# A change to a kernel

A Trainium2 kernel in Tile for eight cores. Each change is traced through the code before it is run; then its result is given, and at the end why.

## The inputs

From the reference program:

~~~python
kernel_name = 'mk_seq_postln_d1_jaxref_r4_3b8f8a'
~~~

The reference program's inputs, by name, type and shape, before any split over the cores:

~~~text
L0_attn_hidden_states: bfloat16 [8, 512, 512]
L0_attn_in_proj_w: bfloat16 [2048, 512]
L0_attn_conv_w: bfloat16 [1024, 4]
L0_attn_conv_b: bfloat16 [1024]
L0_attn_x_proj_w: bfloat16 [64, 1024]
L0_attn_dt_proj_w: bfloat16 [1024, 32]
L0_attn_dt_proj_b: bfloat16 [1024]
L0_attn_A_log: bfloat16 [1024, 16]
L0_attn_D: bfloat16 [1024]
L0_attn_out_proj_w: bfloat16 [512, 1024]
L0_ffn_gate_w: bfloat16 [8, 512]
L0_ffn_expert_w: bfloat16 [8, 512, 512]
L0_ffn_expert_b: bfloat16 [8, 512]
~~~

## The kernel

This version passes the check below.

~~~python
from concourse import mybir
import concourse.bass as bass
F32 = mybir.dt.float32
BF = mybir.dt.bfloat16
FH = mybir.dt.float16
AF = mybir.ActivationFunctionType
ALU = mybir.AluOpType
AX = ("core_a", "core_b", "hbm")
T = 128
NCH = 4
M = 8
NS = 16
NG = NCH * M * 4
def input_shard_spec():
    return {
        "L0_attn_hidden_states": (AX, None, None),
        "L0_ffn_expert_w": (AX, None, None),
        "L0_attn_out_proj_w": (None, AX),
    }
def kernel(tc, ins, outs):
    nc = tc.nc
    PS = bass.MemoryType.PSUM
    g = {k.split("_", 2)[2] if k.startswith("L0_attn") or k.startswith("L0_ffn") else k: v for k, v in ins.items()}
    hid, w_in, conv_w, conv_b = g["hidden_states"], g["in_proj_w"], g["conv_w"], g["conv_b"]
    w_x, w_dt, b_dt, A_log, D_, w_o = g["x_proj_w"], g["dt_proj_w"], g["dt_proj_b"], g["A_log"], g["D"], g["out_proj_w"]
    gate_w, ew, eb = g["gate_w"], g["expert_w"], g["expert_b"]
    out = outs[0]
    groups = [list(range(8))]
    from contextlib import ExitStack
    with ExitStack() as st:
        pool = lambda name, bufs, **k: st.enter_context(tc.tile_pool(name=name, bufs=bufs, **k))
        cst = pool("cst", 1)
        stg = pool("stg", 2)
        wk = pool("wk", 2)
        wk1 = pool("wk1", 1)
        wk3 = pool("wk3", 3)
        dr = pool("dr", 2, space=bass.MemoryType.DRAM)
        pA = pool("pA", 2, space=PS)
        pB = pool("pB", 2, space=PS)
        pY = pool("pY", 1, space=PS)
        pM = pool("pM", 3, space=PS)
        st.enter_context(tc.manual_schedule(engines=None))
        x_sb = cst.tile([128, NCH, 512], BF, name="x_sb")
        ident = cst.tile([128, 128], BF, name="ident")
        identh = cst.tile([128, 128], FH, name="identh")
        ones = cst.tile([128, T], BF, name="ones")
        cw16 = cst.tile([128, M, 5], BF, name="cw16")
        cw = cst.tile([128, M, 5], F32, name="cw")
        smallw = wk.tile([128, 2048], BF, name="h")
        xpn = smallw[:, 0:1024]
        dtn = smallw[:, 1024:2048].rearrange("p (m k) -> p m k", m=M)
        al = cst.tile([128, M, NS], BF, name="al")
        A32 = cst.tile([128, M, NS], F32, name="A32")
        D16 = cst.tile([128, M], BF, name="D16")
        gwn = wk.tile([128, 512], BF, name="te")
        ebp = cst.tile([128, 512], BF, name="ebp")
        bias1 = cst.tile([128, 1], F32, name="bias1")
        g16 = cst.tile([128, 128], BF, name="g16")
        wT = cst.tile([128, 4, 2048], BF, name="wT")
        wall = cst.tile([128, 8, 5, 512], BF, name="wall")
        Dw = cst.tile([128, M, 5, 128], BF, name="Dw")
        DA = cst.tile([128, M, NS, 128], BF, name="DA")
        DD = cst.tile([128, M, 128], BF, name="DD")
        xpT = cst.tile([128, M, 128], BF, name="xpT")
        dtT = cst.tile([128, 1024], BF, name="dtT")
        gwT = cst.tile([128, 4, 128], BF, name="gwT")
        hl = cst.tile([128, M, NS], BF, name="hl")
        NDA = 6
        dAb = [cst.tile([128, 4, T], F32, name=f"dA{i}") for i in range(NDA)]
        py4 = pY.tile([128, 4, T], F32, name="py4")
        wxs = stg.tile([128, 8, 512], BF, name="stg")
        wzs = stg.tile([128, 8, 512], BF, name="stg")
        nc.sync.dma_start(out=x_sb[:, 0, :], in_=hid[0, 0:128, :])
        for i in range(2):
            nc.sync.dma_start(out=wxs[:, 4 * i:4 * i + 4, :], in_=w_in[512 * i:512 * i + 512, :].rearrange("(m p) k -> p m k", p=128))
        nc.scalar.dma_start(out=cw16[:, :, 0:4], in_=conv_w[:, :].rearrange("(m p) k -> p m k", p=128))
        nc.scalar.dma_start(out=cw16[:, :, 4:5], in_=conv_b[:].rearrange("(m p o) -> p m o", p=128, o=1))
        nc.scalar.dma_start(out=al[:], in_=A_log[:, :].rearrange("(m p) n -> p m n", p=128))
        nc.gpsimd.memset(ident[:], 1.0)
        nc.gpsimd.affine_select(out=ident[:], in_=ident[:], pattern=[[-1, 128]], compare_op=ALU.is_equal, fill=0.0, base=0, channel_multiplier=1)
        nc.gpsimd.memset(smallw[:], 0.0)
        nc.gpsimd.memset(bias1[:], 1.0)
        nc.gpsimd.affine_select(out=bias1[:], in_=bias1[:], pattern=[[0, 1]], compare_op=ALU.is_equal, fill=0.0, base=-32, channel_multiplier=1)
        nc.gpsimd.memset(gwn[:], 0.0)
        nc.gpsimd.memset(ones[:], 1.0)
        nc.gpsimd.tensor_copy(identh[:], ident[:])
        for i in range(NDA):
            nc.gpsimd.memset(dAb[i][:, :, 0:1], 0.0)
        nc.scalar.dma_start(out=xpn[0:32, :], in_=w_x[0:32, :])
        nc.scalar.dma_start(out=xpn[64:80, :], in_=w_x[48:64, :])
        nc.scalar.dma_start(out=xpn[96:112, :], in_=w_x[32:48, :])
        nc.scalar.dma_start(out=dtn[:, :, 0:32], in_=w_dt[:, :].rearrange("(m p) k -> p m k", p=128))
        nc.scalar.dma_start(out=dtn[:, :, 32:33], in_=b_dt[:].rearrange("(m p o) -> p m o", p=128, o=1))
        nc.sync.dma_start(out=D16[:], in_=D_[:].rearrange("(m p) -> p m", p=128))
        for i in range(2):
            nc.sync.dma_start(out=wzs[:, 4 * i:4 * i + 4, :], in_=w_in[1024 + 512 * i:1536 + 512 * i, :].rearrange("(m p) k -> p m k", p=128))
        nc.sync.dma_start(out=x_sb[:, 1:4, :], in_=hid[0, 128:512, :].rearrange("(c p) k -> p c k", p=128))
        nc.sync.dma_start(out=gwn[0:8, :], in_=gate_w[:, :])
        alt = [0]
        def pmt(dt=F32, shape=(4, 128)):
            if wide[0]:
                alt[0] = (alt[0] + 1) % 7
                p, nm = [(pM, "pm"), (pA, "pa"), (pM, "pm"), (pB, "pb"), (pM, "pm"), (pA, "pa"), (pB, "pb")][alt[0]]
                return p.tile([128, *shape], dt, name=nm)
            return pM.tile([128, *shape], dt, name="pm")
        wide = [True]
        def acopy(d, s):
            nc.scalar.copy(d, s)
        def vcopy(d, s):
            nc.vector.tensor_copy(d, s)
        def transpose4(dst, srcs, ev, dt=BF):
            p = pmt(dt)
            for j, s in enumerate(srcs):
                nc.tensor.transpose(p[:, j, :], s, (ident if dt == BF else identh)[:])
            ev(dst, p[:])
        def load_exp_ln():
            nc.scalar.add_instruction(mybir.InstLoadActFuncSet(name=nc.get_next_instruction_name(), act_func_set_id=6, engine=mybir.EngineType.Activation))
        def prep_w(half, m, ev):
            src = wzs if half else wxs
            mm = half * 8 + m
            transpose4(wT[:, :, mm * 128:(mm + 1) * 128], [src[:, m, kt * 128:(kt + 1) * 128] for kt in range(4)], ev)
        def prep_Dw(hf):
            for m in range(hf * 4, hf * 4 + 4):
                for k in range(5):
                    nc.vector.tensor_scalar(out=Dw[:, m, k, :], in0=ident[:], scalar1=cw[:, m, k:k + 1], scalar2=None, op0=ALU.mult)
        def prep_xpT(hf, ev):
            transpose4(xpT[:, hf * 4:hf * 4 + 4, :], [xpn[:, (hf * 4 + j) * 128:(hf * 4 + j + 1) * 128] for j in range(4)], ev)
        def prep_dtT(hf, ev):
            transpose4(dtT[:, hf * 512:(hf + 1) * 512].rearrange("p (j d) -> p j d", j=4), [dtn[:, hf * 4 + j, :] for j in range(4)], ev)
        def prep_DA_v(m):
            for n in range(NS):
                nc.vector.tensor_scalar(out=DA[:, m, n, :], in0=ident[:], scalar1=A32[:, m, n:n + 1], scalar2=None, op0=ALU.mult)
        def prep_DA_p(m):
            nc.gpsimd.tensor_tensor(out=DA[:, m], in0=ident[:].unsqueeze(1).to_broadcast([128, NS, 128]),
                                    in1=A32[:, m].unsqueeze(2).to_broadcast([128, NS, 128]), op=ALU.mult)
        def prep_DD():
            nc.gpsimd.tensor_tensor(out=DD[:], in0=ident[:].unsqueeze(1).to_broadcast([128, M, 128]),
                                    in1=D16[:].unsqueeze(2).to_broadcast([128, M, 128]), op=ALU.mult)
        own = {}
        def own_load():
            own["n"] = stg.tile([128, 8, 512], BF, name="stg")
            nc.sync.dma_start(out=own["n"][:, 0:4, :], in_=ew[0].rearrange("(a p) k -> p a k", p=128))
            nc.sync.dma_start(out=own["n"][:, 4, :].rearrange("p (a k) -> p a k", a=4), in_=w_o[:, :].rearrange("(a p) k -> p a k", p=128))
            nc.sync.dma_start(out=ebp[0:8, :], in_=eb[:, :])
            own["t"] = stg.tile([128, 8, 512], BF, name="stg")
        def own_T(i):
            n, t = own["n"], own["t"]
            if i < 4:
                srcs = [n[:, a, i * 128:(i + 1) * 128] for a in range(4)]
            else:
                srcs = [n[:, 4, a * 128:(a + 1) * 128] for a in range(4)]
            transpose4(t[:, i, :].rearrange("p (a o) -> p a o", a=4), srcs, acopy)
        def own_send():
            with tc.collective(replica_groups=groups, shared_outs=[wall[:]], sems=1) as cc:
                (recv,) = cc.sems
                inc = cc.remote_dma_broadcast_einops(wall[:], own["t"][:, 0:5, :], remote_sem=recv, repeat="R p a f -> S p R a f")
                cc.wait_inc(recv, inc, acquire=[wall[:]])
        def prep_gate():
            transpose4(gwT[:], [gwn[:, kt * 128:(kt + 1) * 128] for kt in range(4)], acopy)
        S = [dict() for _ in range(NCH)]
        def pro_xT(c):
            s = S[c]
            s["xT"] = wk1.tile([128, 4, T], BF, name="xT")
            transpose4(s["xT"][:], [x_sb[:, c, kt * 128:(kt + 1) * 128] for kt in range(4)], acopy)
            s["xin"] = wk.tile([128, M, 3 + T], FH, name="xin")
            if c == 0:
                nc.gpsimd.memset(s["xin"][:, :, 0:3], 0.0)
            else:
                nc.gpsimd.tensor_copy(s["xin"][:, :, 0:3], S[c - 1]["xin"][:, :, T:T + 3])
        def mm_w(c, p, j, m):
            for kt in range(4):
                nc.tensor.matmul(p[:, j, :], wT[:, kt, m * 128:(m + 1) * 128], S[c]["xT"][:, kt, :], start=(kt == 0), stop=(kt == 3))
        def pro_in(c, i, ev=acopy):
            s = S[c]
            if i % 2 == 0:
                s["pin"] = pmt()
            p = s["pin"]
            for j in (2 * (i % 2), 2 * (i % 2) + 1):
                mm_w(c, p, j, (i // 2) * 4 + j)
            if i % 2:
                hf = i // 2
                ev(s["xin"][:, hf * 4:hf * 4 + 4, 3:3 + T], p[:])
        def pro_conv(c, i):
            s = S[c]
            if i % 2 == 0:
                s["pc", i // 2] = pmt()
            p = s["pc", i // 2]
            for j in (2 * (i % 2), 2 * (i % 2) + 1):
                m = (i // 2) * 4 + j
                for k in range(4):
                    nc.tensor.matmul(p[:, j, :], Dw[:, m, k, :], s["xin"][:, m, k:k + T], start=(k == 0), stop=False)
                nc.tensor.matmul(p[:, j, :], Dw[:, m, 4, :], ones[:], start=False, stop=True)
        def pro_z(c, i):
            s = S[c]
            if i % 2 == 0:
                s["pz", i // 2] = pmt()
            for j in (2 * (i % 2), 2 * (i % 2) + 1):
                mm_w(c, s["pz", i // 2], j, 8 + (i // 2) * 4 + j)
            if i == 0:
                s["sz"] = wk.tile([128, M, T], FH, name="sz")
            if i % 2:
                hf = i // 2
                acopy(s["sz"][:, hf * 4:hf * 4 + 4, :], s["pz", hf][:])
        def silu_x(c, hf):
            s = S[c]
            if hf == 0:
                s["xc"] = wk.tile([128, M, T], FH, name="xc")
            nc.scalar.activation(s["xc"][:, hf * 4:hf * 4 + 4, :], s["pc", hf][:], AF.Silu)
        def silu_z(c):
            sz = S[c]["sz"]
            nc.scalar.activation(sz[:], sz[:], AF.Silu)
        def pro_silu(c):
            silu_x(c, 0)
            silu_x(c, 1)
            silu_z(c)
            load_exp_ln()
        def pro_xp(c):
            s = S[c]
            xc = s["xc"]
            p = pmt(F32, (512,))
            for m in range(M):
                nc.tensor.matmul(p[:, 0:T], xpT[:, m, :], xc[:, m, :], start=(m == 0), stop=(m == M - 1))
            for m in range(M):
                nc.tensor.matmul(p[:, T:T + NS], xc[:, m, :], xpT[:, m, 96:112], start=(m == 0), stop=(m == M - 1))
            s["dtC"] = wk.tile([128, T], BF, name="dtC")
            nc.scalar.activation(s["dtC"][:], p[:, 0:T], AF.Identity, bias=bias1[:])
            s["BT"] = wk.tile([128, NS], F32, name="BT")
            nc.scalar.copy(s["BT"][:], p[:, T:T + NS])
            cd = dr.tile([NS, T], BF, name="cd")
            nc.sync.dma_start(out=cd[:], in_=s["dtC"][64:80, :])
            s["Cb"] = wk.tile([128, NS, T], BF, name="Cb")
            nc.sync.dma_start(out=s["Cb"][:], in_=cd[:].partition_broadcast(128))
        def pro_Bd(c, q):
            s = S[c]
            if q == 0:
                s["Bd"] = wk.tile([128, NS, T], BF, name="Bd")
            if c == 0:
                for n in range(4 * q, 4 * q + 4):
                    nc.vector.tensor_scalar(out=s["Bd"][:, n, :], in0=ident[:], scalar1=s["BT"][:, n:n + 1], scalar2=None, op0=ALU.mult)
            else:
                nc.gpsimd.tensor_tensor(out=s["Bd"][:, 4 * q:4 * q + 4, :], in0=ident[:].unsqueeze(1).to_broadcast([128, 4, 128]),
                                        in1=s["BT"][:, 4 * q:4 * q + 4].unsqueeze(2).to_broadcast([128, 4, 128]), op=ALU.mult)
        def pro_dt(c, hf):
            s = S[c]
            if hf == 0:
                s["dl"] = wk.tile([128, M, T], BF, name="dl")
            p = pmt()
            for j in range(4):
                m = hf * 4 + j
                nc.tensor.matmul(p[:, j, :], dtT[:, m * 128:(m + 1) * 128], s["dtC"][:], start=True, stop=True)
            a = wk.tile([128, 4, T], F32, name="spa")
            nc.scalar.activation(a[:], p[:], AF.Abs)
            nc.scalar.activation(a[:], a[:], AF.Exp, scale=-1.0)
            nc.scalar.activation(a[:], a[:], AF.Ln, bias=1.0)
            s["spp", hf] = (p, a)
        def pro_sp(c, hf):
            s = S[c]
            p, a = s["spp", hf]
            sl = slice(hf * 4, hf * 4 + 4)
            nc.vector.scalar_tensor_tensor(out=s["dl"][:, sl, :], in0=p[:], scalar=0.0, in1=a[:], op0=ALU.max, op1=ALU.add)
            u = wk.tile([128, 4, T], BF, name="u")
            nc.vector.tensor_tensor(out=u[:], in0=s["dl"][:, sl, :], in1=s["xc"][:, sl, :], op=ALU.mult)
            s["u", hf] = u
        def pro_u(c, hf):
            s = S[c]
            if hf == 0:
                s["uT"] = wk.tile([128, 1024], BF, name="uT")
            transpose4(s["uT"][:, hf * 512:(hf + 1) * 512].rearrange("p (j d) -> p j d", j=4), [s["u", hf][:, j, :] for j in range(4)], acopy)
        def pro_da0(c):
            s = S[c]
            e = wk1.tile([128, M, NS], F32, name="e0")
            nc.gpsimd.tensor_tensor(out=e[:], in0=A32[:], in1=s["dl"][:, :, 0:1].to_broadcast([128, M, NS]), op=ALU.mult)
            s["da0"] = wk1.tile([128, M, NS], F32, name="da0")
            nc.scalar.activation(s["da0"][:], e[:], AF.Exp)
        gt = {}
        def g_pa(G):
            c, m, q = G // 32, (G // 4) % 8, G % 4
            s = S[c]
            pa = pA.tile([128, 4, T], F32, name="pa")
            for j in range(4):
                nc.tensor.matmul(pa[:, j, :], DA[:, m, 4 * q + j, :], s["dl"][:, m, :], start=True, stop=True)
            s["pa", m, q] = pa
        def g_exp(G):
            c, m, q = G // 32, (G // 4) % 8, G % 4
            dA = dAb[G % NDA]
            nc.scalar.activation(dA[:, :, 1:], S[c]["pa", m, q][:, :, 1:], AF.Exp)
        def g_pb(G):
            c, m, q = G // 32, (G // 4) % 8, G % 4
            s = S[c]
            pb = pB.tile([128, 4, T], F32, name="pb")
            nc.tensor.matmul(pb[:].rearrange("p a t -> p (a t)"), s["uT"][:, m * 128:(m + 1) * 128],
                             s["Bd"][:, 4 * q:4 * q + 4, :].rearrange("p a t -> p (a t)"), start=True, stop=(c == 0))
            if c > 0:
                nc.tensor.matmul(pb[:, :, 0], ident[:], gt[c, m][:, 4 * q:4 * q + 4], start=False, stop=True)
            s["pb", m, q] = pb
        def g_gt(c, m):
            if 0 < c < NCH:
                gt[c, m] = wk.tile([128, NS], BF, name="gt")
                nc.gpsimd.tensor_tensor(out=gt[c, m][:], in0=S[c]["da0"][:, m, :], in1=hl[:, m, :], op=ALU.mult)
        def g_scan(G):
            c, m, q = G // 32, (G // 4) % 8, G % 4
            s = S[c]
            if q == 0:
                s["h", m] = wk.tile([128, NS, T], BF, name="h")
            nc.vector.tensor_tensor_scan(s["h", m][:, 4 * q:4 * q + 4, :].rearrange("p a t -> p (a t)"),
                                         dAb[G % NDA][:].rearrange("p a t -> p (a t)"), s["pb", m, q][:].rearrange("p a t -> p (a t)"),
                                         0.0, ALU.mult, ALU.add)
        def g_prod(G):
            c, m, q = G // 32, (G // 4) % 8, G % 4
            s = S[c]
            h = s["h", m]
            pr = wk3.tile([128, 8, T], BF, name="pr")
            k = 4 * (q - 1)
            nc.gpsimd.tensor_tensor(out=pr[:], in0=h[:, k:k + 8, :], in1=s["Cb"][:, k:k + 8, :], op=ALU.mult)
            s["pr", m, q] = pr
            if q == 3 and c + 1 < NCH:
                nc.gpsimd.tensor_copy(hl[:, m, :], h[:, :, T - 1])
        def g_py(G, half):
            c, m, q = G // 32, (G // 4) % 8, G % 4
            s = S[c]
            py = py4[:, m % 4, :]
            if q == 1 and half == 0:
                nc.tensor.matmul(py, DD[:, m, :], s["xc"][:, m, :], start=True, stop=False)
            for j in range(4 * half, 4 * half + 4):
                nc.tensor.matmul(py, ident[:], s["pr", m, q][:, j, :], start=False, stop=(q == 3 and j == 7))
        def g_gate(c, m):
            s = S[c]
            if m == 0:
                s["yg"] = wk1.tile([128, M, T], BF, name="yg")
            nc.vector.tensor_tensor(out=s["yg"][:, m, :], in0=py4[:, m % 4, :], in1=s["sz"][:, m, :], op=ALU.mult)
        def ln_stats(src, eps=1e-5):
            st6 = wk.tile([128, 6], F32, name="st6")
            mv = wk.tile([128, 2], F32, name="mv")
            rs = wk.tile([128, 2], F32, name="rs")
            ve = wk.tile([128, 2], F32, name="ve")
            nc.vector.bn_stats(st6[:], src)
            nc.vector.bn_aggr(mv[:], st6[:])
            nc.vector.tensor_scalar(out=ve[:, 0:1], in0=mv[:, 1:2], scalar1=eps, scalar2=None, op0=ALU.add)
            nc.vector.tensor_scalar(out=ve[:, 1:2], in0=mv[:, 0:1], scalar1=-1.0, scalar2=None, op0=ALU.mult)
            nc.scalar.activation(rs[:, 0:1], ve[:, 0:1], AF.Ln)
            nc.scalar.activation(rs[:, 0:1], rs[:, 0:1], AF.Exp, scale=-0.5)
            nc.scalar.activation(rs[:, 1:2], ve[:, 1:2], AF.Copy, scale=rs[:, 0:1])
            return rs
        def ln_apply(dst, src, rs):
            nc.scalar.activation(dst, src, AF.Identity, bias=rs[:, 1:2], scale=rs[:, 0:1])
        def epi_out(c, i):
            s = S[c]
            if i == 0:
                s["po"] = pmt(F32, (512,))
                nc.tensor.matmul(s["po"][:], ident[:], x_sb[:, c, :], start=True, stop=False)
            for m in ((0, 1), (2, 3, 4), (5, 6, 7))[i]:
                nc.tensor.matmul(s["po"][:], s["yg"][:, m, :], wall[:, m, 4, :], start=False, stop=(m == M - 1))
        def epi_ln1(c):
            s = S[c]
            s["rs1"] = ln_stats(s["po"][:])
            s["x1"] = wk1.tile([128, 512], FH, name="x1")
            ln_apply(s["x1"][:], s["po"][:], s["rs1"])
        def epi_x1T(c):
            s = S[c]
            s["x1T"] = wk1.tile([128, 4, T], FH, name="x1T")
            transpose4(s["x1T"][:], [s["x1"][:, kt * 128:(kt + 1) * 128] for kt in range(4)], acopy, FH)
        def epi_gate1(c):
            s = S[c]
            p = pmt(F32, (512,))
            for kt in range(4):
                nc.tensor.matmul(p[:, 0:8], s["x1T"][:, kt, :], gwT[:, kt, 0:8], start=(kt == 0), stop=(kt == 3))
            lg = wk1.tile([128, 8], F32, name="lg")
            nc.vector.tensor_copy(lg[:], p[:, 0:8])
            t8 = wk1.tile([128, 8], F32, name="t8")
            nc.vector.max(t8[:], lg[:])
            nm = wk1.tile([128, 1], F32, name="nm")
            nc.vector.tensor_scalar(out=nm[:], in0=t8[:, 0:1], scalar1=-1.0, scalar2=None, op0=ALU.mult)
            e8 = wk1.tile([128, 8], F32, name="e8")
            nc.scalar.activation(e8[:], lg[:], AF.Exp, bias=nm[:])
            s["gate"] = (lg, t8, e8)
        def epi_gate2(c):
            s = S[c]
            lg, t8, e8 = s["gate"]
            ge = wk.tile([128, 8], F32, name="ge")
            sm = wk.tile([128, 1], F32, name="sm")
            nc.vector.scalar_tensor_tensor(out=ge[:], in0=lg[:], scalar=t8[:, 1:2], in1=e8[:], op0=ALU.is_ge, op1=ALU.mult, accum_out=sm[:])
            nc.vector.reciprocal(sm[:], sm[:])
            nc.vector.tensor_scalar(out=ge[:], in0=ge[:], scalar1=sm[:], scalar2=None, op0=ALU.mult)
            s["ge"] = ge
            nc.vector.tensor_copy(g16[:, 0:8], ge[:])
        def epi_gate3(c):
            s = S[c]
            pt = pmt(BF)
            nc.tensor.transpose(pt[:, 0, :], g16[:], ident[:])
            s["gT"] = wk1.tile([128, 128], BF, name="gT")
            nc.scalar.copy(s["gT"][:], pt[:, 0, :])
        def epi_moe_mm(c, e):
            s = S[c]
            p = pmt(F32, (512,))
            for kt in range(4):
                nc.tensor.matmul(p[:], s["x1T"][:, kt, :], wall[:, e, kt, :], start=(kt == 0), stop=(kt == 3))
            s["pe", e] = p
        def epi_moe_ev(c, e):
            s = S[c]
            te = wk.tile([128, 512], BF, name="te")
            nc.scalar.activation(te[:], s["pe", e][:], AF.Copy, scale=s["ge"][:, e:e + 1])
            s["te", e] = te
        def epi_moe_pf(c):
            s = S[c]
            s["pf"] = pmt(F32, (512,))
            nc.tensor.matmul(s["pf"][:], identh[:], s["x1"][:], start=True, stop=False)
            nc.tensor.matmul(s["pf"][:], s["gT"][:], ebp[:], start=False, stop=False)
        def epi_moe_acc(c, e):
            s = S[c]
            nc.tensor.matmul(s["pf"][:], ident[:], s["te", e][:], start=False, stop=(e == 7))
        def epi_fin(c):
            s = S[c]
            rs = ln_stats(s["pf"][:])
            s["res"] = wk1.tile([128, 512], BF, name="res")
            ln_apply(s["res"][:], s["pf"][:], rs)
        def epi_send(c):
            s = S[c]
            ev = stg.tile([128, 8, 512], BF, name="stg")
            with tc.collective(replica_groups=groups, shared_outs=[ev[:]], sems=1) as cc:
                (recv,) = cc.sems
                inc = cc.remote_dma_broadcast_einops(ev[:], s["res"][:], remote_sem=recv, repeat="R p f -> S p R f")
                cc.wait_inc(recv, inc, acquire=[ev[:]])
            s["ev"] = ev
        def epi_store(c):
            nc.sync.dma_start(out=out[:, c * 128:(c + 1) * 128, :].rearrange("r p f -> p r f"), in_=S[c]["ev"][:])
        def U(cost, gap, f, *a):
            return (cost, gap, lambda: f(*a))
        def pro_phase1(c):
            L = [U(264, 0, pro_xT, c)]
            L += [U(528, 1 if i == 0 else 0, pro_in, c, i) for i in range(4)]
            L += [U(528, 0, pro_z, c, i) for i in range(4)]
            L += [U(660, 0, pro_conv, c, i) for i in range(4)]
            return L
        def pro_phase2(c):
            A = [U(1100, 1, pro_xp, c), U(264, 1, pro_dt, c, 0), U(0, 1, pro_sp, c, 0), U(264, 0, pro_dt, c, 1), U(0, 1, pro_sp, c, 1), U(0, 0, pro_da0, c)]
            B = [U(0, 0, pro_Bd, c, 0), U(264, 1, pro_u, c, 0), U(0, 0, pro_Bd, c, 1), U(264, 0, pro_u, c, 1), U(0, 0, pro_Bd, c, 2), U(0, 0, pro_Bd, c, 3)]
            return A, B
        def weave(A, B):
            out_ = []
            na, nb = len(A), len(B)
            ib = 0
            for ia, a in enumerate(A):
                out_.append(a)
                while ib * na < (ia + 1) * nb and ib < nb:
                    out_.append(B[ib])
                    ib += 1
            return out_ + B[ib:]
        def moe_units(c):
            L = []
            for e in range(8):
                L.append(U(1060, 0, epi_moe_mm, c, e))
                L.append(U(0, 0, epi_moe_ev, c, e))
                if e == 0:
                    L.append(U(530, 0, epi_moe_pf, c))
                else:
                    L.append(U(264, 0, epi_moe_acc, c, e - 1))
            L.append(U(264, 1, epi_moe_acc, c, 7))
            L.append(U(0, 0, epi_fin, c))
            return L
        def bg_list(c):
            if c == 0:
                L = []
                for m in range(8):
                    L.append(U(264, 0, prep_w, 1, m, acopy))
                L += [U(528, 1 if i == 0 else 0, pro_z, 0, i) for i in range(4)]
                L.append(U(0, "hole3", lambda: [silu_z(0), load_exp_ln()]))
                L.append(U(0, 0, own_load))
                L += pro_phase1(1)
                L.append(U(0, "hole4", pro_silu, 1))
                A, B = pro_phase2(1)
                L += A + weave(B, [U(264, 0, own_T, i) for i in range(5)] + [U(264, 0, prep_gate)])
                L.append(U(0, 0, own_send))
                return L
            e = c - 1
            E1 = [U(800, 0, epi_out, e, 0), U(800, 0, epi_out, e, 1), U(800, 0, epi_out, e, 2), U(0, 1, epi_ln1, e)]
            E2 = [U(264, 2, epi_x1T, e), U(100, 1, epi_gate1, e), U(0, 2, epi_gate2, e), U(60, 1, epi_gate3, e)]
            if c + 1 < NCH:
                P1 = pro_phase1(c + 1)
                L = P1[0:5] + [U(0, "s8", lambda: None)] + E1[0:3] + P1[5:9] + E1[3:] + P1[9:11] + E2[0:1] + P1[11:]
                A, B = pro_phase2(c + 1)
                L += [U(0, "hole4", pro_silu, c + 1)] + weave(A, E2[1:])
                L += weave(moe_units(e), B)
            else:
                L = [U(0, "s8", lambda: None)] + E1 + E2 + moe_units(e)
            L += [U(0, 2, epi_send, e), U(0, 5, epi_store, e)]
            return L
        nc.vector.tensor_copy(cw[:], cw16[:])
        prep_Dw(0)
        pro_xT(0)
        load_exp_ln()
        nc.scalar.activation(A32[:], al[:], AF.Exp)
        nc.gpsimd.tensor_scalar(out=A32[:], in0=A32[:], scalar1=-1.0, scalar2=None, op0=ALU.mult)
        for m in range(3, 6):
            prep_DA_p(m)
        prep_DD()
        for m in range(8):
            prep_w(0, m, acopy if m % 2 else vcopy)
            if m in (3, 5):
                pro_in(0, (m - 3) // 2, acopy)
            if m == 7:
                pro_in(0, 2, acopy)
                pro_in(0, 3, acopy)
        prep_Dw(1)
        prep_xpT(0, vcopy)
        prep_xpT(1, vcopy)
        for i in range(4):
            pro_conv(0, i)
        silu_x(0, 0)
        silu_x(0, 1)
        load_exp_ln()
        prep_dtT(0, vcopy)
        prep_dtT(1, vcopy)
        prep_DA_v(0)
        pro_xp(0)
        pro_dt(0, 0)
        pro_dt(0, 1)
        for q in range(4):
            pro_Bd(0, q)
        pro_sp(0, 0)
        pro_sp(0, 1)
        pro_u(0, 0)
        pro_u(0, 1)
        prep_DA_v(1)
        prep_DA_v(2)
        nc.gpsimd.memset(g16[:], 0.0)
        nc.gpsimd.memset(ebp[:], 0.0)
        for m in range(6, 8):
            prep_DA_p(m)
        wide[0] = False
        LE = NDA - 2
        npa = 0
        exp_done = {-1: 0.0, -2: 0.0}
        act_free = 0.0
        for n in range(2):
            g_pa(n)
            g_exp(n)
            exp_done[n] = 0.0
            npa += 1
        g_pb(0)
        bg = []
        PYL = 4
        GTL = 3
        for G in range(NG + PYL + GTL + 1):
            k = G % 32
            if k == 0 and G < NG:
                assert not bg, len(bg)
                bg = bg_list(G // 32)
                total = sum(u[0] for u in bg)
                nun = len(bg)
                spent, since, done = 0.0, 9, 0
            if G + 1 < NG:
                g_pb(G + 1)
            emitted = 0
            while npa < NG and npa <= G + LE and emitted < 2 and (exp_done[npa - 2] <= G + 0.5 or npa <= G + 1):
                g_pa(npa)
                g_exp(npa)
                act_free = max(act_free, G) + 0.45
                exp_done[npa] = act_free
                npa += 1
                emitted += 1
            if G < NG:
                g_scan(G)
                if G % 2 == 1:
                    g_prod(G)
                if G % 4 == 1 and G + 4 < NG:
                    g_gt((G + 4) // 32, ((G + 4) // 4) % 8)
            for half in range(2):
                P = G - PYL - half
                if P >= 0 and P % 2 == 1 and P < NG:
                    g_py(P, half)
            P = G - PYL - GTL
            if P >= 0 and P % 4 == 0:
                g_gate((P - 1) // 32, ((P - 1) // 4) % 8) if P > 0 else None
            since += 1
            here = 0.0
            last = (k == 31 or G >= NG - 1)
            while bg:
                cost, gap, f = bg[0]
                hole = 0
                if gap == "s8":
                    if k < 8:
                        break
                elif isinstance(gap, str):
                    hole = int(gap[4:])
                elif since < gap and not last:
                    break
                if not last and cost and (spent + cost / 2 > total * (k + 1) / 30.0 or (here and here + cost > 1400)):
                    break
                here += cost
                bg.pop(0)
                f()
                act_free = max(act_free, G) + hole
                spent += cost
                done += 1
                since = 0
        wide[0] = True
        c = NCH - 1
        for i in range(3):
            epi_out(c, i)
        epi_ln1(c)
        epi_x1T(c)
        epi_gate1(c)
        epi_gate2(c)
        for e in range(8):
            epi_moe_mm(c, e)
            if e == 1:
                epi_gate3(c)
                epi_moe_pf(c)
            epi_moe_ev(c, e)
            if e > 1:
                epi_moe_acc(c, e - 1)
            elif e == 1:
                epi_moe_acc(c, 0)
        epi_moe_acc(c, 7)
        epi_fin(c)
        epi_send(c)
        epi_store(c)
~~~

## The check

Each version is built for the chip and then run in the instruction-level simulator with its race detector on. The run must end, and the outputs must be finite and agree with the reference within bounds. A version can fail by a data race, a semaphore race, a deadlock, NaN or inf, wrong values, a read of memory that it has not written, or a refusal by the build. The simulator fills memory that was never written with NaN and refuses most reads of bytes that still belong to an earlier tile. Tile gives a tile its slot at its first write; tiles of one tag take their slots in the order in which the code first writes them, while other ready work may be reordered; a deadlock over slots is found when the kernel is built.

## Change 1, to the kernel above

~~~diff
--- before.py
+++ after.py
@@ -52,7 +52,7 @@
         al = cst.tile([128, M, NS], BF, name="al")
         A32 = cst.tile([128, M, NS], F32, name="A32")
         D16 = cst.tile([128, M], BF, name="D16")
-        gwn = wk.tile([128, 512], BF, name="te")
+        gwn = wk3.tile([128, 512], BF, name="te")
         ebp = cst.tile([128, 512], BF, name="ebp")
         bias1 = cst.tile([128, 1], F32, name="bias1")
         g16 = cst.tile([128, 128], BF, name="g16")
@@ -258,7 +258,7 @@
             p, a = s["spp", hf]
             sl = slice(hf * 4, hf * 4 + 4)
             nc.vector.scalar_tensor_tensor(out=s["dl"][:, sl, :], in0=p[:], scalar=0.0, in1=a[:], op0=ALU.max, op1=ALU.add)
-            u = wk.tile([128, 4, T], BF, name="u")
+            u = wk1.tile([128, 4, T], BF, name="u")
             nc.vector.tensor_tensor(out=u[:], in0=s["dl"][:, sl, :], in1=s["xc"][:, sl, :], op=ALU.mult)
             s["u", hf] = u
         def pro_u(c, hf):
@@ -397,7 +397,7 @@
             s["pe", e] = p
         def epi_moe_ev(c, e):
             s = S[c]
-            te = wk.tile([128, 512], BF, name="te")
+            te = wk3.tile([128, 512], BF, name="te")
             nc.scalar.activation(te[:], s["pe", e][:], AF.Copy, scale=s["ge"][:, e:e + 1])
             s["te", e] = te
         def epi_moe_pf(c):
@@ -424,7 +424,11 @@
         def epi_store(c):
             nc.sync.dma_start(out=out[:, c * 128:(c + 1) * 128, :].rearrange("r p f -> p r f"), in_=S[c]["ev"][:])
         def U(cost, gap, f, *a):
-            return (cost, gap, lambda: f(*a))
+            def run():
+                f(*a)
+            run.conv = f is pro_conv
+            return (cost, gap, run)
+        EPACE = [0.0, 10400.0, 10400.0]
         def pro_phase1(c):
             L = [U(264, 0, pro_xT, c)]
             L += [U(528, 1 if i == 0 else 0, pro_in, c, i) for i in range(4)]
@@ -445,44 +449,34 @@
                     out_.append(B[ib])
                     ib += 1
             return out_ + B[ib:]
-        def moe_units(c):
-            L = []
+        def epi_units(c):
+            L = [U(800, 0, epi_out, c, 0), U(800, 0, epi_out, c, 1), U(800, 0, epi_out, c, 2), U(0, 1, epi_ln1, c),
+                 U(264, 3, epi_x1T, c), U(100, 1, epi_gate1, c), U(0, 1, epi_gate2, c), U(60, 1, epi_gate3, c)]
             for e in range(8):
                 L.append(U(1060, 0, epi_moe_mm, c, e))
                 L.append(U(0, 0, epi_moe_ev, c, e))
-                if e == 0:
+                if e == 1:
                     L.append(U(530, 0, epi_moe_pf, c))
-                else:
-                    L.append(U(264, 0, epi_moe_acc, c, e - 1))
-            L.append(U(264, 1, epi_moe_acc, c, 7))
-            L.append(U(0, 0, epi_fin, c))
+                elif e > 1:
+                    L.append(U(264, 0, epi_moe_acc, c, e - 2))
+            L += [U(264, 1, epi_moe_acc, c, 6), U(264, 0, epi_moe_acc, c, 7), U(0, 0, epi_fin, c), U(0, 2, epi_send, c), U(0, 5, epi_store, c)]
             return L
-        def bg_list(c):
+        def pro_list(c):
+            L = []
             if c == 0:
-                L = []
                 for m in range(8):
                     L.append(U(264, 0, prep_w, 1, m, acopy))
                 L += [U(528, 1 if i == 0 else 0, pro_z, 0, i) for i in range(4)]
                 L.append(U(0, "hole3", lambda: [silu_z(0), load_exp_ln()]))
                 L.append(U(0, 0, own_load))
-                L += pro_phase1(1)
-                L.append(U(0, "hole4", pro_silu, 1))
-                A, B = pro_phase2(1)
-                L += A + weave(B, [U(264, 0, own_T, i) for i in range(5)] + [U(264, 0, prep_gate)])
-                L.append(U(0, 0, own_send))
+            if c + 1 == NCH:
                 return L
-            e = c - 1
-            E1 = [U(800, 0, epi_out, e, 0), U(800, 0, epi_out, e, 1), U(800, 0, epi_out, e, 2), U(0, 1, epi_ln1, e)]
-            E2 = [U(264, 2, epi_x1T, e), U(100, 1, epi_gate1, e), U(0, 2, epi_gate2, e), U(60, 1, epi_gate3, e)]
-            if c + 1 < NCH:
-                P1 = pro_phase1(c + 1)
-                L = P1[0:5] + [U(0, "s8", lambda: None)] + E1[0:3] + P1[5:9] + E1[3:] + P1[9:11] + E2[0:1] + P1[11:]
-                A, B = pro_phase2(c + 1)
-                L += [U(0, "hole4", pro_silu, c + 1)] + weave(A, E2[1:])
-                L += weave(moe_units(e), B)
-            else:
-                L = [U(0, "s8", lambda: None)] + E1 + E2 + moe_units(e)
-            L += [U(0, 2, epi_send, e), U(0, 5, epi_store, e)]
+            P1 = pro_phase1(c + 1)
+            A, B = pro_phase2(c + 1)
+            if c > 0:
+                P1 = P1[:5] + [U(0, "s8", lambda: None)] + P1[5:]
+            L += P1 + [U(0, "hole4", pro_silu, c + 1)]
+            L += A + (B if c > 0 else weave(B, [U(264, 0, own_T, i) for i in range(5)] + [U(264, 0, prep_gate)] + [U(0, 0, own_send)]))
             return L
         nc.vector.tensor_copy(cw[:], cw16[:])
         prep_Dw(0)
@@ -537,17 +531,48 @@
             exp_done[n] = 0.0
             npa += 1
         g_pb(0)
-        bg = []
         PYL = 4
-        GTL = 3
-        for G in range(NG + PYL + GTL + 1):
+        pq, eq = [], []
+        locked = False
+        state = {"p": [0.0, 0.0, 9], "e": [0.0, 0.0, 9]}
+        def pop(q, key, limit, here, k, force):
+            nonlocal locked, act_free
+            stt = state[key]
+            used = 0.0
+            while q:
+                cost, gap, f = q[0]
+                hole = 0
+                if gap == "s8":
+                    if k < 8:
+                        break
+                elif isinstance(gap, str):
+                    hole = int(gap[4:])
+                elif stt[2] < gap and not force:
+                    break
+                if cost and not force and (stt[0] + cost / 2 > limit or (here + used and here + used + cost > 1500)):
+                    break
+                q.pop(0)
+                f()
+                act_free = max(act_free, G) + hole
+                stt[0] += cost
+                used += cost
+                stt[2] = 0
+                if key == "p":
+                    locked = (locked or f.conv) and not hole
+            return used
+        for G in range(NG + PYL + 3):
             k = G % 32
+            c = G // 32
             if k == 0 and G < NG:
-                assert not bg, len(bg)
-                bg = bg_list(G // 32)
-                total = sum(u[0] for u in bg)
-                nun = len(bg)
-                spent, since, done = 0.0, 9, 0
+                assert not pq, len(pq)
+                pq = pro_list(c)
+                state["p"] = [0.0, sum(u[0] for u in pq), 9]
+            if k == 8 and 0 < c < NCH:
+                eq += epi_units(c - 1)
+                state["e"][1] += sum(u[0] for u in epi_units(c - 1))
+            P = G - PYL - 2
+            if P >= 0 and P % 4 == 3:
+                g_gate(P // 32, (P // 4) % 8)
             if G + 1 < NG:
                 g_pb(G + 1)
             emitted = 0
@@ -568,31 +593,20 @@
                 P = G - PYL - half
                 if P >= 0 and P % 2 == 1 and P < NG:
                     g_py(P, half)
-            P = G - PYL - GTL
-            if P >= 0 and P % 4 == 0:
-                g_gate((P - 1) // 32, ((P - 1) // 4) % 8) if P > 0 else None
-            since += 1
-            here = 0.0
-            last = (k == 31 or G >= NG - 1)
-            while bg:
-                cost, gap, f = bg[0]
-                hole = 0
-                if gap == "s8":
-                    if k < 8:
-                        break
-                elif isinstance(gap, str):
-                    hole = int(gap[4:])
-                elif since < gap and not last:
-                    break
-                if not last and cost and (spent + cost / 2 > total * (k + 1) / 30.0 or (here and here + cost > 1400)):
-                    break
-                here += cost
-                bg.pop(0)
-                f()
-                act_free = max(act_free, G) + hole
-                spent += cost
-                done += 1
-                since = 0
+            if G >= NG:
+                continue
+            for key in state:
+                state[key][2] += 1
+            PEND = 27.0
+            here = pop(pq, "p", state["p"][1] * (k + 1) / PEND, 0.0, k, k >= 28)
+            if eq and not locked:
+                if c < NCH - 1:
+                    lim = EPACE[c] * (k - 7) / 24.0 + sum(EPACE[1:c])
+                else:
+                    lim = sum(EPACE) + (state["e"][1] - sum(EPACE)) * (k + 1) / 30.0
+                pop(eq, "e", lim, here, k, False)
+        while eq:
+            eq.pop(0)[2]()
         wide[0] = True
         c = NCH - 1
         for i in range(3):
~~~

### Trace

**Step 1. Hunks in order.**
- `gwn` and the `te` tiles of `epi_moe_ev` move from `wk` (2 slots) to `wk3` (3 slots), tag `te`, 1 KiB each.
- `u` moves from `wk` (2 slots) to `wk1` (1 slot), 1 KiB each.
- `U` wraps the call and marks `run.conv`. `EPACE` is new.
- `moe_units`/`bg_list` become `epi_units`/`pro_list`. `acc` lags `ev` by two experts, and `pro_u` comes after all of A for c > 0.
- The main loop uses two queues, `pq` and `eq`, with a `locked` flag for PSUM tag `pm` (3 slots). `g_gate` moves from the end of the trip to its start, at `P = G - PYL - 2`, `P % 4 == 3`.
- The trip's tail calls `pop`, then drains `eq`.

**Step 2. Tag `te`.** The order is `mm e`, `ev e`, `acc e-2`. At e = 3, `ev 3` needs the slot of te 0 (`gwn` has long been read by `prep_gate`), and `acc 0` was emitted at e = 2. Three tiles live, three slots. The tail emits `acc(e-1)` after `ev e`, so two live. In `epi_units`, `acc 6` and `acc 7` follow after the loop. This closes. In space, `te` grows by 1 KiB and `u` shrinks by 1 KiB.

**Step 3. `pm` slots and `locked`.** Can `pc0`, `pc1`, `pf` and a `pe` be open together? `epi_moe_ev` has cost 0 and gap 0, so it is popped in the same `pop` as its `mm`; a `pe` never waits unread behind the lock. With conv open, `eq` is held by `if eq and not locked`, and the unit with hole 4 (`pro_silu`) clears it. At most `pc0`, `pc1` and one of `po`/`pf` stay open: three. Closed by `locked = (locked or f.conv) and not hole`.

**Step 4. `g_gate` coverage.** The last product group is 127. `g_py(127, 1)` is emitted at G = 132, and the gate at G = 133 (P = 127, c = 3, m = 7). The range ends at 134. The first gate is P = 3 at G = 9, after `g_py(3, 1)` at G = 8. Values and slices are right.

**Step 5. One slot of `u`, before the loop.** `pro_sp(0,0)`, `pro_sp(0,1)`, `pro_u(0,0)`: the second `u` write on VectorE needs the first `u` released by the transposes of `pro_u(0,0)` on TensorE. Nothing ahead of those transposes on TensorE needs VectorE work behind the second `u` write. No cycle here.

**Step 6. One slot of `u`, in chunk 0.** When are `pro_sp(1,1)` and `pro_u(1,0)` popped? The total is 2112 + 2112 + 7128 + 1628 + 528 + 1584 = 15092, so the limit is about 559 × (k+1).
- k = 0 to 3 take the eight `prep_w`; k = 4 to 7 take `pro_z(0,·)`, the hole-3 unit, `own_load`, `pro_xT(1)`.
- k = 8 to 11 take `pro_in`, 12 to 15 `pro_z`, 16 to 19 `pro_conv`, with `pro_silu` also at 19 (spent 11352).
- `pro_xp`: 11352 + 550 = 11902 exceeds 11738 at k = 20 and fits at 21. `pro_dt(1,0)` at 22; `pro_sp(1,0)` and `pro_dt(1,1)` at 23.
- k = 24: `pro_sp(1,1)`, `pro_da0`, `pro_Bd 0`, `own_T 0`, `own_T 1`. Then `pro_u(1,0)` has gap 1 and breaks.
- k = 25: `pro_u(1,0)`.

At G = 25 the trip first emits `g_gate`: P = 19, 19 % 4 = 3, so `g_gate(0, 4)` on VectorE, behind the waiting `u` write of G = 24. Then `g_py(21, 0)`: q = 1, half 0, the DD matmul into `py4[:, 1, :]`. `py4` is [4, 128] fp32 = 2 KiB, one bank, and the gate reads `py4[:, 0, :]` of the same bank. The Trainium skill, page "PSUM — Partial Sum Buffer", says two engines on one bank × quadrant collide even at disjoint columns; Tile orders such a pair within a tensor. So the matmul waits for the gate. The transposes that free `u` stand behind that matmul on TensorE. The circle is: `u` write → `u` transposes → DD matmul → gate → `u` write.

**Step 7. Does the emission order bind?** The code opens `tc.manual_schedule(engines=None)`. Its body is not printed; the name and the hand-placed order suggest each engine keeps code order. Were ready work free to pass, VectorE could run the gate first and this circle would open. That remains the uncertainty.

**Step 8. The one slot of `yg` against the earlier gate.** `yg` is `wk1.tile([128, M, T], BF, name="yg")`, made at m = 0 of each chunk. `g_gate(1, 0)` is P = 35, so G = 41, k = 9. Its first write needs `yg` of chunk 0 released, which needs `epi_out(0, 0..2)` on TensorE. `eq` receives these at k = 8, with limit `10400 * (k - 7) / 24`, about 433 per trip:
- k = 8: 0 + 400 ≤ 433, `epi_out(0,0)` at the earliest.
- k = 9: 800 + 400 = 1200 > 867, break. k = 10: limit 1300, `epi_out(0,1)`.
- k = 11: 1600 + 400 = 2000 > 1733, break. k = 12: limit 2167, `epi_out(0,2)`.

So the release comes at G = 44 or later, while the gate sits on VectorE at G = 41 ahead of `g_scan(41)`. On TensorE at G = 41, `g_py(37, 0)` writes the `py4` bank after the gate. At G = 42, `g_pb(43)` needs the slot of `pb(41)`, which `g_scan(41)` frees. Both stand ahead of `epi_out(0,2)`. This is a second circle over a slot.

In the passing order the gate of m = 0 came at k = 11, at the end-of-trip place, and the old pacing (about 774 per trip, 1400 cap) allowed the three `epi_out` units at k = 8, 9, 10.

**Step 9. The other `u` trips.** Chunk 1: the limit is about 344 × (k+1), `pro_sp(2,1)` at k = 26, `pro_u(2,0)` at k = 27 (G = 59). No gate falls at 59 (59 - 6 = 53, remainder 1), and `g_pb(60)` needs only scan 58, ahead of the `u` write. That trip is free.

**Step 10. Weighing.** No wrong index, illegal operand or unwritten read was found. Two slot circles were: `u` at G = 24/25 is met first, `yg` at G = 41 to 44 is broader. Both are certain if each engine keeps the written order. The forecast is a deadlock over tile slots, found at the build. A pass would require the scheduler to pull the gate or `epi_out` ahead of blocked work.

Verdict before the run: it deadlocks (chance of passing: 14 in 100).

### Result

The version deadlocked.

~~~text
concourse.bass_interp.DeadlockException: Deadlock detected!
Tile u_1171 (needed by I-1172, InstTensorTensor from kernel.py::262) is waiting for a slot of tag 'u' (without tag= or offset=, a tile's tag is its name) of pool 'wk1' (bufs=1); all of that tag's slots are held by u_1139.
If the tiles on a line above must be live at the same time, raise bufs= for their tag or give some of them another tag.
Core 0, ins I-1191, InstTensorTensor from kernel.py::330 deadlocked waiting for instruction I-1172, InstTensorTensor from kernel.py::262 to start in instruction I-1191
Core 0, ins I-1206, InstTensorScalarPtr from kernel.py::305 deadlocked waiting for instruction I-1191, InstTensorTensor from kernel.py::330 to start in instruction I-1206
Core 0, ins I-1208, InstTensorTensor from kernel.py::314 deadlocked waiting for instruction I-1206, InstTensorScalarPtr from kernel.py::305 to complete in instruction I-1208
Core 0, ins I-1209, InstMatmult from kernel.py::323 deadlocked waiting for instruction I-1191, InstTensorTensor from kernel.py::330 to complete in instruction I-1209
Core 0, ins I-1210, InstMatmult from kernel.py::325 deadlocked waiting for instruction I-1191, InstTensorTensor from kernel.py::330 to complete in instruction I-1210
Core 0, ins I-1210, InstMatmult from kernel.py::325 deadlocked waiting for instruction I-1209, InstMatmult from kernel.py::323 to start in instruction I-1210
Core 0, ins I-1211, InstMatmult from kernel.py::325 deadlocked waiting for instruction I-1191, InstTensorTensor from kernel.py::330 to complete in instruction I-1211
Core 0, ins I-1211, InstMatmult from kernel.py::325 deadlocked waiting for instruction I-1210, InstMatmult from kernel.py::325 to start in instruction I-1211
Core 0, ins I-1212, InstMatmult from kernel.py::325 deadl
~~~

## Trying a fix

Step 6 found it: `u_1171` (I-1172) waits for `u_1139`, gate I-1191 stands behind it, and DD matmul I-1209 waits for that gate. Emit `pro_u(c, 0)` before `pro_sp(c, 1)`. Step 8's `yg` needs two slots; `spa` can yield one if `pro_sp(0, 0)` precedes `pro_dt(0, 1)`.

~~~diff
--- before.py
+++ after.py
@@ -249,5 +249,5 @@
                 m = hf * 4 + j
                 nc.tensor.matmul(p[:, j, :], dtT[:, m * 128:(m + 1) * 128], s["dtC"][:], start=True, stop=True)
-            a = wk.tile([128, 4, T], F32, name="spa")
+            a = wk1.tile([128, 4, T], F32, name="spa")
             nc.scalar.activation(a[:], p[:], AF.Abs)
             nc.scalar.activation(a[:], a[:], AF.Exp, scale=-1.0)
@@ -327,5 +327,5 @@
             s = S[c]
             if m == 0:
-                s["yg"] = wk1.tile([128, M, T], BF, name="yg")
+                s["yg"] = wk.tile([128, M, T], BF, name="yg")
             nc.vector.tensor_tensor(out=s["yg"][:, m, :], in0=py4[:, m % 4, :], in1=s["sz"][:, m, :], op=ALU.mult)
         def ln_stats(src, eps=1e-5):
@@ -437,6 +437,6 @@
             return L
         def pro_phase2(c):
-            A = [U(1100, 1, pro_xp, c), U(264, 1, pro_dt, c, 0), U(0, 1, pro_sp, c, 0), U(264, 0, pro_dt, c, 1), U(0, 1, pro_sp, c, 1), U(0, 0, pro_da0, c)]
-            B = [U(0, 0, pro_Bd, c, 0), U(264, 1, pro_u, c, 0), U(0, 0, pro_Bd, c, 1), U(264, 0, pro_u, c, 1), U(0, 0, pro_Bd, c, 2), U(0, 0, pro_Bd, c, 3)]
+            A = [U(1100, 1, pro_xp, c), U(264, 1, pro_dt, c, 0), U(0, 1, pro_sp, c, 0), U(264, 0, pro_dt, c, 1), U(264, 0, pro_u, c, 0), U(0, 1, pro_sp, c, 1), U(0, 0, pro_da0, c)]
+            B = [U(0, 0, pro_Bd, c, 0), U(0, 0, pro_Bd, c, 1), U(264, 1, pro_u, c, 1), U(0, 0, pro_Bd, c, 2), U(0, 0, pro_Bd, c, 3)]
             return A, B
         def weave(A, B):
@@ -508,10 +508,10 @@
         pro_xp(0)
         pro_dt(0, 0)
+        pro_sp(0, 0)
         pro_dt(0, 1)
+        pro_u(0, 0)
         for q in range(4):
             pro_Bd(0, q)
-        pro_sp(0, 0)
         pro_sp(0, 1)
-        pro_u(0, 0)
         pro_u(0, 1)
         prep_DA_v(1)
~~~

Every reuse of `u`, `spa` and `yg` now waits only for work written earlier. `yg` and `spa` are both 2 KiB, so their exchanged slots leave the space total unchanged. `pm` peaks at three: the second `pro_dt` tile, `pf`, and one short-lived tile. Two `yg` slots suffice even when an epilogue runs late, since its `epi_out` ends before the gates two chunks on. A hidden slot or order fault elsewhere is the remaining risk. Chance of passing: 86 in 100.

The patched version passed the check.

The pass confirms that the build gets through and the values hold; the patched version was not run on a chip. The patch cures the fault for the check, and `u` keeps one slot. It gives up an overlap: with one `spa` slot, the second `Abs` waits for the first `pro_sp`. A second `u` slot, 1 KiB more, would be another place to open the first circle. No run tested the `yg` and `spa` hunks alone.

## Why change 1 failed

A tile of a one-slot tag may be written only once the last read of the tile before it has ended. With each engine in written order, that read must not stand behind work that waits for the write. The rule for a shared bank, from the Trainium skill's PSUM page, tied the DD matmul to the gate. Before the change, two slots of `u` let its write go ahead, and for `yg` the three `epi_out` units came before the next chunk's first gate.

On a chip. The build stops while the instructions are being ordered, so no program exists and nothing reaches a chip.

The trace in hindsight. The forecast was right, by the reported cause. Step 6 decided it; its pacing (15092 in all, `pro_sp(1,1)` at k = 24, `pro_u(1,0)` at 25, P = 19, `g_py(21, 0)`) recounts correctly. One clause is false: Step 1 has the trip's tail drain `eq`, while `while eq:` stands after the loop over G and runs once. The verdict does not rest on it.

Step 7 rested on a guess about `manual_schedule`, whose body is left out; "to start in" in the message settles that VectorE kept the written order for the gate, and TensorE for the matmuls listed.

Step 8's second circle was never reached by a run, since the build stopped earlier. Its numbers recount: gate at G = 41, the third `epi_out` at G = 44 at the earliest, old total 23230 and 774 per trip. The patched version does not have it: `yg` has two slots there.

To carry over. When a change takes slots from a tag in a hand-ordered kernel, walk the pacing from the write that needs a freed slot to the last read that frees it. Check whether that read, or anything ahead of it on its engine, waits on work behind that write, directly or through other engines. A shared PSUM bank and a slot are two ways for such a wait to arise; any data dependency is another. Where a change moves a write earlier or its release later, recount the slots of that tag too.
